# A change to a kernel

A Trainium2 kernel in Tile. Each change is traced through the code before it is run; then its result is given, and at the end why.

## The inputs

From the reference program:

~~~python
kernel_name = 'mk_flamingo_gated_d2_seqx_r4_4bfe82'
~~~

The reference program's inputs, by name, type and shape:

~~~text
x: float32 [4, 1024, 256]
ctx_1024: float32 [4, 77, 256]
mask_BxS2_bf0: bool [4, 77]
g_xattn: float32 [2]
g_ffn: float32 [2]
L0_xattn_Wq_c: float32 [256, 256]
L0_xattn_bq_c: float32 [256]
L0_xattn_Wk_s: float32 [256, 256]
L0_xattn_bk_s: float32 [256]
L0_xattn_Wv_s: float32 [256, 256]
L0_xattn_bv_s: float32 [256]
L0_xattn_Wq_s: float32 [256, 256]
L0_xattn_bq_s: float32 [256]
L0_xattn_Wk_c: float32 [256, 256]
L0_xattn_bk_c: float32 [256]
L0_xattn_Wv_c: float32 [256, 256]
L0_xattn_bv_c: float32 [256]
L0_xattn_Wg: float32 [256, 512]
L0_xattn_bg: float32 [256]
L0_ffn_Wr: float32 [256, 8]
L0_ffn_Wi: float32 [8, 256, 256]
L0_ffn_Wo: float32 [8, 256, 256]
L1_xattn_W: float32 [256, 256]
L1_xattn_b: float32 [256]
L1_ffn_w1_w: float32 [1024, 256]
L1_ffn_w1_s: float32 [1024]
L1_ffn_w2_w: float32 [1024, 256]
L1_ffn_w2_s: float32 [1024]
L1_ffn_h1_w: float32 [1024, 1024]
L1_ffn_h1_s: float32 [1024]
L1_ffn_h2_w: float32 [1024, 1024]
L1_ffn_h2_s: float32 [1024]
L1_ffn_w3_w: float32 [256, 1024]
L1_ffn_w3_s: float32 [256]
~~~

## The kernel

This version passes the check below. Lines that stand in the diff are not repeated here, as marked.

~~~python
from contextlib import ExitStack
import concourse.bass as bass
import concourse.tile as tile
from concourse import mybir
# ... lines 5 to 10 stand in the diff
AX = mybir.AxisListType
P = 128
NB, S, D = 4, 1024, 256
L = 77
NL = NB * L
E = 8
HID = 1024
DK = D // P
HK = HID // P
T4 = 4
TOK = T4 * P
NBLK = NB * S // TOK
PER_B = S // TOK
EPS = 1e-5
BIASES = ["L0_xattn_bk_s", "L0_xattn_bv_s", "L0_xattn_bq_s", "L0_xattn_bv_c", "L0_xattn_bq_c",
          "L0_xattn_bk_c", "L1_xattn_b"]
SCALES = ["L1_ffn_w1_s", "L1_ffn_w2_s", "L1_ffn_h1_s", "L1_ffn_h2_s"]
COL = {n: DK * i for i, n in enumerate(BIASES)}
COL |= {n: DK * len(BIASES) + HK * i for i, n in enumerate(SCALES)}
NCOL = DK * len(BIASES) + HK * len(SCALES)
@with_exitstack
# ... lines 32 to 54 stand in the diff
        return vecs[:, COL[name] + i : COL[name] + i + 1]
    x = [const.tile([P, T4, D], F32, tag=f"x{i}", name=f"x{i}") for i in range(NBLK)]
    def load_x(i):
# ... lines 58 to 96 stand in the diff
        nc.vector.tensor_reduce(sm, s, AX.X, ALU.add)
        rc = small.tile([P, T4], F32, tag="rc", name=f"rc_{name}")
# ... lines 99 to 128 stand in the diff
    load_x(1)
    wqT = square("Wq_sT")
# ... lines 131 to 156 stand in the diff
            pp = ps(f"p_{name}_{j}")[:, :NL]
            mm(pp, [(w[:, k, j * P : (j + 1) * P], src[:, k, :]) for k in range(DK)])
            if bias is None:
                nc.scalar.copy(o[:, j, :], pp)
            elif relu:
                nc.vector.tensor_scalar(o[:, j, :], pp, col(bias, j), 0.0, ALU.add, ALU.max)
# ... lines 163 to 293 stand in the diff
            return v.unsqueeze(2).to_broadcast([P, T4, E])
        def first_of(v, tag):
            m = new(f"{tag}m", 1)
            nc.vector.tensor_reduce(m, v, AX.X, ALU.max)
            eq = new(f"{tag}e")
            nc.vector.tensor_tensor(eq, v, wide(m), ALU.is_equal)
            nc.vector.tensor_tensor(
                eq, eq, rank.unsqueeze(1).to_broadcast([P, T4, E]), ALU.mult
            )
            nc.vector.tensor_reduce(m, eq, AX.X, ALU.max)
            nc.vector.tensor_tensor(eq, eq, wide(m), ALU.is_equal)
            return eq
        lg, mx = new("lg"), new("lm", 1)
        nc.vector.tensor_reduce(mx, pl, AX.X, ALU.max)
        nc.vector.tensor_tensor(lg, pl, wide(mx), ALU.subtract)
        one = first_of(lg, "f1")
        rest = new("rest")
        nc.vector.scalar_tensor_tensor(rest, one, -3.0e38, lg, ALU.mult, ALU.add)
        two = first_of(rest, "f2")
        w, sm, rc = new("w"), new("ws", 1), new("wr", 1)
        nc.scalar.activation(w, lg, AF.Exp)
        nc.vector.tensor_reduce(sm, w, AX.X, ALU.add)
        nc.vector.reciprocal(rc, sm)
        nc.vector.tensor_tensor(one, one, two, ALU.add)
        nc.vector.tensor_tensor(w, w, one, ALU.mult)
        nc.vector.tensor_tensor(w, w, wide(rc), ALU.mult)
        state["b", i] = xnT, w
    def b_back(i):
        xnT, w = state.pop(("b", i))
# ... lines 323 to 399 stand in the diff
            expert_weights(e)
        if b + 1 < NB:
            a_front(b + 1)
# ... lines 403 to 431 stand in the diff
    pos = (np.arange(S, dtype=f) + f(0.5)) * f(L / S) - f(0.5)
    pos = np.clip(pos, f(0.0), f(L - 1))
    lo = np.floor(pos).astype(np.int32)
    hi = np.minimum(lo + 1, L - 1)
    w = (pos - lo.astype(f)).astype(f)
    m = np.zeros((L, S), f)
    np.add.at(m, (lo, np.arange(S)), f(1.0) - w)
    np.add.at(m, (hi, np.arange(S)), w)
    return m
def kernel(**inputs):
    import numpy as np
    import concourse.bacc as bacc
    from concourse.bass_utils import run_bass_kernel_spmd
    v = {k: np.asarray(i) for k, i in inputs.items()}
    def columns(name):
        return v[name].reshape(-1, P).T
    arrays = {
        "x": v["x"].reshape(NB * S, D),
# ... lines 450 to 455 stand in the diff
        "interp": _interp_matrix(),
        "Wk_sT": v["L0_xattn_Wk_s"].T,
        "Wq_c": v["L0_xattn_Wq_c"],
        "Wq_sT": v["L0_xattn_Wq_s"].T,
        "Wk_c": v["L0_xattn_Wk_c"],
        "Wv_sT": v["L0_xattn_Wv_s"].T,
        "Wv_cT": v["L0_xattn_Wv_c"].T,
        "WgT": v["L0_xattn_Wg"].T,
        "L0_ffn_WiT": v["L0_ffn_Wi"].transpose(0, 2, 1),
        "L1_xattn_WT": v["L1_xattn_W"].T,
    }
    for n in ("L0_xattn_bv_s", "L0_xattn_bv_c", "L0_xattn_bg", "L0_ffn_Wr", "L0_ffn_Wo",
              "L1_ffn_w3_s"):
        arrays[n] = v[n]
    for n in ("w1_w", "w2_w", "h1_w", "h2_w", "w3_w"):
        arrays[f"L1_ffn_{n}T"] = v[f"L1_ffn_{n}"].T
    nc = bacc.Bacc("TRN2", target_bir_lowering=False, num_devices=1)
    fed, aps = {}, {}
    for name, arr in arrays.items():
        arr = np.ascontiguousarray(arr)
        fed[f"in_{name}"] = arr
        aps[name] = nc.dram_tensor(
            f"in_{name}", arr.shape, mybir.dt.from_np(arr.dtype), kind="ExternalInput"
        ).ap()
    o = nc.dram_tensor("out_x", (NB * S, D), F32, kind="ExternalOutput").ap()
    with tile.TileContext(nc) as tc:
        flamingo(tc, aps, o)
    r = run_bass_kernel_spmd(nc, [fed], core_ids=[0])
    return r.results[0]["out_x"].reshape(NB, S, D)
~~~

## The check

Each version is built for the chip and then run in the instruction-level simulator with its race detector on. The run must end, and the outputs must be finite and agree with the reference within bounds. A version can fail by a data race, a semaphore race, a deadlock, NaN or inf, wrong values, a read of memory that it has not written, or a refusal by the build. The simulator fills memory that was never written with NaN and refuses most reads of bytes that still belong to an earlier tile. Tile gives a tile its slot at its first write; tiles of one tag take their slots in the order in which the code first writes them, while other ready work may be reordered; a deadlock over slots is found when the kernel is built. The race detector takes semaphore waits and drains, with what follows from them, as order. Queue order serves between TensorE's matmuls and transposes, except in the row-tile case below; on another engine it does not order a compute instruction's write after an earlier compute instruction's read, whatever the distance. It also counts as data races, when nothing orders them, two engines on one PSUM bank and 32-partition quadrant, reads included; two matmuls from different row tiles of one tiling mode into one bank and quadrant; and two Pool instructions in which different Q7 cores both read or both write the same 16 partitions, the cores being counted from each operand's start partition. A wait on an engine's compute instruction covers its earlier compute instructions. Most reads of SBUF or PSUM bytes last written under another tensor's name are refused, padding included.

## Change 1, to the kernel above

~~~diff
--- before.py
+++ after.py
@@ -5,6 +5,8 @@
 from concourse._compat import with_exitstack
 from concourse.masks import make_identity
 F32 = mybir.dt.float32
+F32R = mybir.dt.float32r
+I32 = mybir.dt.int32
 U8 = mybir.dt.uint8
 AF = mybir.ActivationFunctionType
 ALU = mybir.AluOpType
@@ -32,23 +34,28 @@
 def flamingo(ctx: ExitStack, tc: tile.TileContext, a: dict, out: bass.AP):
     nc = tc.nc
     const = ctx.enter_context(tc.tile_pool(name="const", bufs=1))
-    ln = ctx.enter_context(tc.tile_pool(name="ln", bufs=4))
     small = ctx.enter_context(tc.tile_pool(name="small", bufs=4))
-    hp = ctx.enter_context(tc.tile_pool(name="hp", bufs=2))
     psum = ctx.enter_context(tc.tile_pool(name="psum", bufs=8, space=bass.MemoryType.PSUM))
     def ps(name):
         return psum.tile([P, 512], F32, tag="ps", name=name)
     def mm(o, pairs):
         for i, (lhsT, rhs) in enumerate(pairs):
             nc.tensor.matmul(o, lhsT=lhsT, rhs=rhs, start=i == 0, stop=i == len(pairs) - 1)
+    def mm3(o, pairs):
+        mm(o, [p for (lh, ll), (rh, rl) in pairs for p in ((lh, rh), (lh, rl), (ll, rh))])
+    def parts(pool, shape, tag, name, bufs=None):
+        kw = {} if bufs is None else {"bufs": bufs}
+        return tuple(
+            pool.tile(shape, F32R, tag=f"{tag}{s}", name=f"{name}{s}", **kw) for s in "hl"
+        )
+    def both(pair, f):
+        return tuple(f(t) for t in pair)
     def over_free(v, n):
         return v.rearrange("(o d) -> o d", o=1).broadcast_to([n, v.shape[0]])
     def rows(t):
         return t.rearrange("(k p) o -> p k o", p=P)
     ident = const.tile([P, P], F32, name="ident")
     make_identity(nc, ident)
-    eps = const.tile([P, 1], F32, name="eps")
-    nc.gpsimd.memset(eps, EPS)
     vecs = const.tile([P, NCOL], F32, name="vecs")
     nc.sync.dma_start(out=vecs, in_=a["vecs"])
     def col(name, i):
@@ -58,39 +65,46 @@
         nc.sync.dma_start(
             out=x[i], in_=a["x"][i * TOK : (i + 1) * TOK].rearrange("(t p) d -> p t d", p=P)
         )
-    def layernorm(i, what):
+    def layernorm(ln, i, what, whole=False, rows_of=None):
         name = f"{what}_{i}"
         st = small.tile([P, T4, 6], F32, tag="st", name=f"st_{name}")
         mv = small.tile([P, T4, 2], F32, tag="mv", name=f"mv_{name}")
         for t in range(T4):
             nc.vector.bn_stats(out=st[:, t, :], in_=x[i][:, t, :])
             nc.vector.bn_aggr(out=mv[:, t, :], in_=st[:, t, :])
-        sd = small.tile([P, T4], F32, tag="sd", name=f"sd_{name}")
-        nc.scalar.activation(sd, mv[:, :, 1], AF.Sqrt, bias=eps)
         rs = small.tile([P, T4], F32, tag="rs", name=f"rs_{name}")
-        nc.vector.reciprocal(rs, sd)
-        xn = ln.tile([P, T4, D], F32, tag="xn", name=f"xn_{name}")
+        nc.vector.tensor_scalar(rs, mv[:, :, 1], EPS, -0.5, ALU.add, ALU.pow)
+        xn = (rows_of or ln).tile(
+            [P, T4, D], F32, tag="xn", name=f"xn_{name}", bufs=4 if rows_of else 1
+        )
         for t in range(T4):
             nc.vector.tensor_scalar(
                 xn[:, t, :], x[i][:, t, :], mv[:, t, 0:1], rs[:, t : t + 1],
                 ALU.subtract, ALU.mult,
             )
-        xnT = ln.tile([P, DK, TOK], F32, tag="xnT", name=f"xnT_{name}", bufs=3)
+        if whole:
+            xnT = ln.tile([P, DK, TOK], F32, tag="xnTh", name=f"xnT_{name}")
+        else:
+            xnT = parts(ln, [P, DK, TOK], "xnT", f"xnT_{name}")
         for k in range(DK):
             pt = ps(f"pt_{name}_{k}")
             for t in range(T4):
                 nc.tensor.transpose(
                     pt[:, t * P : (t + 1) * P], xn[:, t, k * P : (k + 1) * P], ident
                 )
-            nc.scalar.copy(xnT[:, k, :], pt)
+            if whole:
+                nc.scalar.copy(xnT[:, k, :], pt)
+            else:
+                hi, lo = xnT
+                nc.scalar.copy(hi[:, k, :], pt)
+                nc.vector.tensor_tensor(lo[:, k, :], pt, hi[:, k, :], ALU.subtract)
         return xn, xnT
-    def softmax(pool, scores, add, scale, name):
+    def softmax(pool, scores, scale, name):
         s = pool.tile([P, T4, L], F32, tag="sm", name=f"sm_{name}")
         mx = small.tile([P, T4], F32, tag="mx", name=f"mx_{name}")
-        nc.vector.tensor_tensor(s, scores, add.unsqueeze(1).to_broadcast([P, T4, L]), ALU.add)
-        nc.vector.tensor_reduce(mx, s, AX.X, ALU.max)
+        nc.vector.tensor_reduce(mx, scores, AX.X, ALU.max)
         nc.vector.tensor_tensor(
-            s, s, mx.unsqueeze(2).to_broadcast([P, T4, L]), ALU.subtract
+            s, scores, mx.unsqueeze(2).to_broadcast([P, T4, L]), ALU.subtract
         )
         nc.scalar.activation(s, s, AF.Exp, scale=scale)
         sm = small.tile([P, T4], F32, tag="sum", name=f"sum_{name}")
@@ -99,30 +113,48 @@
         nc.vector.reciprocal(rc, sm)
         nc.vector.tensor_tensor(s, s, rc.unsqueeze(2).to_broadcast([P, T4, L]), ALU.mult)
         return s
-    def attention_scores(xT, kT, b, name):
+    def attention(pool, xT, kT, b, add, scale, name):
+        sp = ps(f"sp_{name}")
+        mm3(sp[:L, :], [
+            (both(kT, lambda t: t[:, k, b * L : (b + 1) * L]), both(xT, lambda t: t[:, k, :]))
+            for k in range(DK)
+        ])
+        sT = pool.tile([L, TOK], F32, tag="sT", name=f"sT_{name}")
+        nc.scalar.activation(sT, sp[:L, :], AF.Identity, bias=add)
         sc = ps(f"sc_{name}")[:, : T4 * L].rearrange("p (t l) -> p t l", l=L)
         for t in range(T4):
-            mm(sc[:, t, :], [
-                (xT[:, k, t * P : (t + 1) * P], kT[:, k, b * L : (b + 1) * L]) for k in range(DK)
-            ])
-        return sc
+            nc.tensor.transpose(sc[:, t, :], sT[:, t * P : (t + 1) * P], ident[:L, :L])
+        return softmax(pool, sc, scale, name)
     def transposed(pool, att, name):
         pt = ps(f"pat_{name}")
         for t in range(T4):
             nc.tensor.transpose(pt[:L, t * P : (t + 1) * P], att[:, t, :], ident)
-        aT = pool.tile([L, TOK], F32, tag="aT", name=f"aT_{name}")
-        nc.scalar.copy(aT, pt[:L, :])
+        aT = parts(pool, [L, TOK], "aT", f"aT_{name}")
+        nc.scalar.copy(aT[0], pt[:L, :])
+        nc.vector.tensor_tensor(aT[1], pt[:L, :], aT[0], ALU.subtract)
         return aT
-    pool_a = ExitStack()
-    ca = pool_a.enter_context(tc.tile_pool(name="ca", bufs=1))
-    wa = pool_a.enter_context(tc.tile_pool(name="wa", bufs=2))
-    def load(pool, name, shape, src, eng=None):
-        t = pool.tile(shape, F32, name=name)
+    def load(pool, name, shape, src, eng=None, dt=F32):
+        t = pool.tile(shape, dt, name=name)
         (eng or nc.sync).dma_start(out=t, in_=src)
         return t
-    def square(name):
-        return load(ca, f"w_{name}", [P, DK, D], rows(a[name]))
-    ctxT = load(ca, "ctxT", [P, DK, NL], rows(a["ctxT"]))
+    def split(pool, src, name):
+        pair = parts(pool, list(src.shape), name, name)
+        nc.scalar.copy(pair[0], src)
+        nc.vector.tensor_tensor(pair[1], src, pair[0], ALU.subtract)
+        return pair
+    def opened(stack, name, bufs, side="right"):
+        return stack.enter_context(
+            tc.tile_pool(name=name, bufs=bufs, side=side, reuse_waits="tile")
+        )
+    upto_c, upto_b, upto_a, setup = ExitStack(), ExitStack(), ExitStack(), ExitStack()
+    cm = opened(upto_c, "cm", 1)
+    ln = opened(upto_c, "ln", 2)
+    cb_ = opened(upto_b, "cb_", 1)
+    ca = opened(upto_a, "ca", 1)
+    cs = opened(setup, "cs", 1)
+    def square(name, pool=None):
+        return load(pool or cs, f"w_{name}", [P, DK, D], rows(a[name]))
+    ctxT = load(cs, "ctxT", [P, DK, NL], rows(a["ctxT"]))
     wkT = square("Wk_sT")
     wq_c = square("Wq_c")
     load_x(0)
@@ -131,26 +163,29 @@
     wk_c = square("Wk_c")
     wvT = square("Wv_sT")
     wgT = load(ca, "wgT", [P, 2 * DK, D], rows(a["WgT"]))
-    wvcT = square("Wv_cT")
-    bvs_bc = load(ca, "bvs_bc", [L, D], over_free(a["L0_xattn_bv_s"], L))
+    wvcT = square("Wv_cT", ca)
+    bvs_bc = load(cs, "bvs_bc", [L, D], over_free(a["L0_xattn_bv_s"], L))
     bvc_bc = load(ca, "bvc_bc", [L, D], over_free(a["L0_xattn_bv_c"], L))
     bg_bc = load(ca, "bg_bc", [L, D], over_free(a["L0_xattn_bg"], L))
     gates = const.tile([P, 4], F32, name="gates")
     nc.sync.dma_start(out=gates[:, 0:2], in_=over_free(a["g_xattn"], P))
     nc.sync.dma_start(out=gates[:, 2:4], in_=over_free(a["g_ffn"], P))
-    interp = load(ca, "interp", [L, S], a["interp"])
+    interp = load(ca, "interp", [L, S], a["interp"], nc.gpsimd, F32R)
     for i in range(2, 4):
         load_x(i)
-    w1xT = load(const, "w1xT", [P, DK, D], rows(a["L1_xattn_WT"]))
-    wr = load(const, "wr", [P, DK, E], rows(a["L0_ffn_Wr"]))
-    mask = const.tile([P, NL], U8, name="mask")
+    w1x_raw = load(cs, "w1x_raw", [P, DK, D], rows(a["L1_xattn_WT"]))
+    wr_raw = load(cs, "wr_raw", [P, DK, E], rows(a["L0_ffn_Wr"]))
+    mask = cs.tile([P, NL], U8, name="mask")
     nc.sync.dma_start(out=mask, in_=over_free(a["mask"], P))
-    cv = load(const, "cv", [L, NB, D], a["ctx"].rearrange("b l d -> l b d"))
+    maskT = load(cs, "maskT", [L, NB], a["maskT"], dt=U8)
+    cv_raw = load(cs, "cv_raw", [L, NB, D], a["ctx"].rearrange("b l d -> l b d"))
     for i in range(4, NBLK):
         load_x(i)
     tg = const.tile([P, 4], F32, name="tg")
     nc.scalar.activation(tg, gates, AF.Tanh)
     GX0, GX1, GF0, GF1 = (tg[:, i : i + 1] for i in range(4))
+    gh = const.tile([P, 1], F32, name="gh")
+    nc.vector.tensor_scalar(gh, GX0, 0.5, None, ALU.mult)
     def context_proj(pool, w, src, name, bias=None, relu=False):
         o = pool.tile([P, DK, NL], F32, name=name)
         for j in range(DK):
@@ -163,131 +198,166 @@
             else:
                 nc.vector.tensor_scalar(o[:, j, :], pp, col(bias, j), None, ALU.add)
         return o
-    kT = context_proj(ca, wkT, ctxT, "kT", "L0_xattn_bk_s")
-    aT0 = context_proj(ca, wq_c, kT, "aT0")
-    qT = context_proj(ca, wqT, ctxT, "qT", "L0_xattn_bq_s")
-    bT0 = context_proj(ca, wk_c, qT, "bT0")
-    vT = context_proj(ca, wvT, ctxT, "vT", "L0_xattn_bv_s")
-    cb = ca.tile([P, NL], F32, name="cb")
-    pcb = ps("pcb")[:, :NL]
-    mm(pcb, [(col("L0_xattn_bq_c", k).to_broadcast([P, P]), kT[:, k, :]) for k in range(DK)])
-    nc.scalar.copy(cb, pcb)
-    dq = ca.tile([L, NB], F32, name="dq")
-    pdq = ps("pdq")
+    kT = context_proj(cs, wkT, ctxT, "kT", "L0_xattn_bk_s")
+    aT0 = split(ca, context_proj(cs, wq_c, kT, "aT0"), "aT0s")
+    qT = context_proj(cs, wqT, ctxT, "qT", "L0_xattn_bq_s")
+    bT0 = split(ca, context_proj(cs, wk_c, qT, "bT0"), "bT0s")
+    vT = context_proj(cs, wvT, ctxT, "vT", "L0_xattn_bv_s")
+    cb = ca.tile([L, 2 * NB], F32, name="cb")
+    pcb = ps("pcb")
     for b in range(NB):
-        mm(pdq[:L, b : b + 1],
-           [(qT[:, k, b * L : (b + 1) * L], col("L0_xattn_bk_c", k)) for k in range(DK)])
-    nc.scalar.copy(dq, pdq[:L, :NB])
-    vg = ca.tile([L, NB, 2 * D], F32, name="vg")
+        sl = slice(b * L, (b + 1) * L)
+        mm(pcb[:L, b : b + 1],
+           [(kT[:, k, sl], col("L0_xattn_bq_c", k)) for k in range(DK)])
+        mm(pcb[:L, NB + b : NB + b + 1],
+           [(qT[:, k, sl], col("L0_xattn_bk_c", k)) for k in range(DK)])
+    nc.scalar.copy(cb, pcb[:L, : 2 * NB])
+    vg = parts(ca, [L, NB, 2 * D], "vg", "vg")
     for b in range(NB):
         sl = slice(b * L, (b + 1) * L)
         pv = ps(f"pv_{b}")
         mm(pv[:L, :D], [(ctxT[:, k, sl], wvT[:, k, :]) for k in range(DK)])
-        tmp = wa.tile([L, D], F32, tag="tmp", name=f"v_{b}")
-        nc.vector.tensor_tensor(tmp, pv[:L, :D], bvs_bc, ALU.add)
-        nc.vector.tensor_scalar(vg[:, b, :D], tmp, GX0[:L], None, ALU.mult)
+        tmp = cs.tile([L, 2 * D], F32, tag="tmp", name=f"v_{b}")
+        nc.vector.tensor_tensor(tmp[:, :D], pv[:L, :D], bvs_bc, ALU.add)
+        nc.vector.tensor_scalar(tmp[:, :D], tmp[:, :D], gh[:L], None, ALU.mult)
         pg = ps(f"pg1_{b}")
         mm(pg[:L, :D], [(vT[:, k, sl], wgT[:, k, :]) for k in range(DK)])
-        nc.scalar.copy(vg[:, b, D:], pg[:L, :D])
+        nc.scalar.copy(tmp[:, D:], pg[:L, :D])
+        nc.scalar.copy(vg[0][:, b, :], tmp)
+        nc.vector.tensor_tensor(vg[1][:, b, :], tmp, vg[0][:, b, :], ALU.subtract)
+    w1x = split(cm, w1x_raw, "w1x")
+    ypT = split(cm, context_proj(cs, w1x_raw, ctxT, "ypT", "L1_xattn_b", relu=True), "ypTs")
+    mf = cs.tile([P, NL], F32, name="mf")
+    nc.vector.tensor_copy(mf, mask)
+    every = cs.tile([P, NB], F32, name="every")
+    nc.vector.tensor_reduce(every, mf.rearrange("p (b l) -> p b l", l=L), AX.X, ALU.min)
+    nc.vector.tensor_scalar(every, every, -3.0e38, -3.0e38, ALU.mult, ALU.add)
+    mb = cm.tile([L, NB], F32, name="mb")
+    nc.vector.tensor_copy(mb, maskT)
+    nc.vector.tensor_tensor(mb, mb, every[:L], ALU.mult)
+    nc.vector.tensor_scalar(cv_raw, cv_raw, GX1[:L], None, ALU.mult)
+    cv = split(cm, cv_raw, "cv")
+    rank = cb_.tile([P, E], F32, name="rank")
+    for e in range(E):
+        nc.gpsimd.memset(rank[:, e : e + 1], float(E - e))
+    wr = split(cb_, wr_raw, "wr")
+    we = parts(cb_, [P, DK, E, D], "we", "we")
+    setup.close()
+    wa = opened(upto_a, "wa", 2)
+    xa = opened(upto_a, "xa", 4)
     SC0 = 1.0 / 16.0
     state = {}
     def a_front(b):
-        xns, xnTs, atts = [], [], []
-        s2 = wa.tile([L, S], F32, tag="s2", name=f"s2_{b}")
+        xns, atts, p2s = [], [], []
+        m2 = small.tile([L, PER_B], F32, tag="m2", name=f"m2_{b}")
         for j in range(PER_B):
-            xn, xnT = layernorm(b * PER_B + j, "a")
-            sc = attention_scores(xnT, aT0, b, f"a_{b}_{j}")
+            xn, xnT = layernorm(ln, b * PER_B + j, "a", rows_of=xa)
+            atts.append(attention(wa, xnT, aT0, b, cb[:, b : b + 1], SC0, f"a_{b}_{j}"))
             p2 = ps(f"p2_{b}_{j}")
-            mm(p2[:L, :], [(bT0[:, k, b * L : (b + 1) * L], xnT[:, k, :]) for k in range(DK)])
-            atts.append(softmax(wa_sm, sc, cb[:, b * L : (b + 1) * L], SC0, f"a_{b}_{j}"))
-            nc.vector.tensor_scalar(
-                s2[:, j * TOK : (j + 1) * TOK], p2[:L, :], dq[:, b : b + 1], None, ALU.add
+            mm3(p2[:L, :], [
+                (both(bT0, lambda t: t[:, k, b * L : (b + 1) * L]),
+                 both(xnT, lambda t: t[:, k, :])) for k in range(DK)
+            ])
+            nc.vector.tensor_reduce(m2[:, j : j + 1], p2[:L, :], AX.X, ALU.max)
+            p2s.append(p2)
+            xns.append(xn)
+        dq = cb[:, NB + b : NB + b + 1]
+        n2 = small.tile([L, 1], F32, tag="n2", name=f"n2_{b}")
+        nc.vector.tensor_reduce(n2, m2, AX.X, ALU.max)
+        nc.vector.tensor_tensor(n2, n2, dq, ALU.add)
+        nc.vector.tensor_tensor(n2, dq, n2, ALU.subtract)
+        nc.vector.tensor_scalar(n2, n2, SC0, None, ALU.mult)
+        t2 = small.tile([L, PER_B], F32, tag="t2", name=f"t2_{b}")
+        s2 = wa.tile([L, S], F32, tag="s2", name=f"s2_{b}", bufs=1)
+        for j in range(PER_B):
+            nc.scalar.activation(
+                s2[:, j * TOK : (j + 1) * TOK], p2s[j][:L, :], AF.Exp, bias=n2, scale=SC0,
+                accum_out=t2[:, j : j + 1],
             )
-            xns.append(xn)
-        m2 = small.tile([L, 1], F32, tag="m2", name=f"m2_{b}")
-        nc.vector.tensor_reduce(m2, s2, AX.X, ALU.max)
-        n2 = small.tile([L, 1], F32, tag="n2", name=f"n2_{b}")
-        nc.vector.tensor_scalar(n2, m2, -SC0, None, ALU.mult)
-        t2 = small.tile([L, 1], F32, tag="t2", name=f"t2_{b}")
-        nc.scalar.activation(s2, s2, AF.Exp, bias=n2, scale=SC0, accum_out=t2)
         r2 = small.tile([L, 1], F32, tag="r2", name=f"r2_{b}")
-        nc.vector.reciprocal(r2, t2)
-        nc.vector.tensor_scalar(s2, s2, r2, None, ALU.mult)
-        state["a", b] = xns, atts, s2
+        nc.vector.tensor_reduce(r2, t2, AX.X, ALU.add)
+        nc.vector.reciprocal(r2, r2)
+        state["a", b] = xns, atts, s2, r2
     def a_back(b):
-        xns, atts, s2 = state.pop(("a", b))
+        xns, atts, s2, r2 = state.pop(("a", b))
         nt = PER_B * T4
-        s2T = wa.tile([P, nt, L], F32, tag="s2T", name=f"s2T_{b}")
+        s2T = wa.tile([P, nt, L], F32, tag="s2T", name=f"s2T_{b}", bufs=1)
         for j in range(PER_B):
             pt = ps(f"ps2T_{b}_{j}")[:, : T4 * L].rearrange("p (t l) -> p t l", l=L)
             for t in range(T4):
                 c = (j * T4 + t) * P
                 nc.tensor.transpose(pt[:, t, :], s2[:, c : c + P], ident[:L, :L])
             nc.scalar.copy(s2T[:, j * T4 : (j + 1) * T4, :], pt)
-        uT = wa.tile([P, DK, L], F32, tag="uT", name=f"uT_{b}")
+        def turned(src, name):
+            pt = ps(f"p_{name}")
+            for k in range(DK):
+                nc.tensor.transpose(
+                    pt[:, k * L : (k + 1) * L], src[:, k * P : (k + 1) * P], ident[:L, :L]
+                )
+            o = wa.tile([P, DK, L], F32, tag="turned", name=name)
+            nc.scalar.copy(o, pt[:, : DK * L].rearrange("p (k l) -> p k l", l=L))
+            return o
         pu = ps(f"pu_{b}")
-        for k in range(DK):
-            mm(pu[:, k * L : (k + 1) * L],
-               [(xns[t // T4][:, t % T4, k * P : (k + 1) * P], s2T[:, t, :]) for t in range(nt)])
-        nc.scalar.copy(uT, pu[:, : DK * L].rearrange("p (k l) -> p k l", l=L))
+        mm(pu[:L, :D], [(s2T[:, t, :], xns[t // T4][:, t % T4, :]) for t in range(nt)])
+        u = wa.tile([L, D], F32, tag="u", name=f"u_{b}", bufs=1)
+        nc.vector.tensor_scalar(u, pu[:L, :D], r2, None, ALU.mult)
+        uT = turned(u, f"uT_{b}")
         pr = ps(f"pr_{b}")
         mm(pr[:L, :D], [(uT[:, k, :], wvcT[:, k, :]) for k in range(DK)])
-        row = wa.tile([L, D], F32, tag="tmp", name=f"row_{b}")
+        row = wa.tile([L, D], F32, tag="row", name=f"row_{b}", bufs=1)
         nc.vector.tensor_tensor(row, pr[:L, :D], bvc_bc, ALU.add)
-        rg = wa.tile([L, D], F32, tag="rg", name=f"rg_{b}")
-        nc.vector.tensor_scalar(rg, row, GX0[:L], None, ALU.mult)
-        ng = wa.tile([L, 2 * D], F32, tag="ng", name=f"ng_{b}")
-        nc.vector.tensor_scalar(ng[:, :D], rg, -1.0, None, ALU.mult)
-        rT = wa.tile([P, DK, L], F32, tag="rT", name=f"rT_{b}")
-        pc = ps(f"pc_{b}")
-        for j in range(DK):
-            mm(pc[:, j * L : (j + 1) * L],
-               [(wvcT[:, k, j * P : (j + 1) * P], uT[:, k, :]) for k in range(DK)])
-            nc.vector.tensor_scalar(
-                rT[:, j, :], pc[:, j * L : (j + 1) * L], col("L0_xattn_bv_c", j), None, ALU.add
-            )
+        ng = wa.tile([L, 2 * D], F32, tag="tmp", name=f"ng_{b}")
+        nc.vector.tensor_scalar(ng[:, :D], row, gh[:L], -1.0, ALU.mult, ALU.mult)
+        rT = turned(row, f"rT_{b}")
         pg = ps(f"pg2_{b}")
         mm(pg[:L, :D], [(rT[:, k, :], wgT[:, DK + k, :]) for k in range(DK)])
         nc.vector.tensor_tensor(ng[:, D:], pg[:L, :D], bg_bc, ALU.add)
+        ngs = parts(wa, [L, 2 * D], "ng", f"ngs_{b}", bufs=1)
+        nc.scalar.copy(ngs[0], ng)
+        nc.vector.tensor_tensor(ngs[1], ng, ngs[0], ALU.subtract)
         for j in range(PER_B):
             i = b * PER_B + j
             aT = transposed(wa, atts[j], f"a_{i}")
-            gate = wa.tile([P, T4, D], F32, tag="gate", name=f"gate_{i}")
             for t in range(T4):
                 c = slice((j * T4 + t) * P, (j * T4 + t + 1) * P)
+                pa = ps(f"pa_{i}_{t}")
+                tc_ = slice(t * P, (t + 1) * P)
                 if t % 2 == 0:
                     pb = ps(f"pb_{i}_{t}")
                 sub = pb[:, (t % 2) * D : (t % 2 + 1) * D]
-                mm(sub, [(interp[:, c], rg)])
-                pa = ps(f"pa_{i}_{t}")
-                mm(pa, [(aT[:, t * P : (t + 1) * P], vg[:, b, :]), (interp[:, c], ng)])
-                g = gate[:, t, :]
-                nc.scalar.activation(g, pa[:, D:], AF.Sigmoid)
-                nc.vector.tensor_tensor(g, g, pa[:, :D], ALU.mult)
-                nc.vector.tensor_tensor(g, g, sub, ALU.add)
-            nc.gpsimd.tensor_tensor(x[i], x[i], gate, ALU.add)
-    we = hp.tile([P, DK, E, D], F32, tag="h", name="we")
+                mm(sub, [(interp[:, c], s[:, :D]) for s in ngs])
+                mm(pa, [(aT[0][:, tc_], vg[0][:, b, :]), (aT[0][:, tc_], vg[1][:, b, :]),
+                        (aT[1][:, tc_], vg[0][:, b, :])] + [(interp[:, c], s) for s in ngs])
+                g = wa.tile([P, D], F32, tag="gate", name=f"gate_{i}_{t}")
+                nc.scalar.activation(g, pa[:, D:], AF.Tanh, scale=0.5)
+                nc.vector.scalar_tensor_tensor(g, g, 1.0, pa[:, :D], ALU.add, ALU.mult)
+                nc.vector.scalar_tensor_tensor(g, sub, -2.0, g, ALU.mult, ALU.add)
+                nc.gpsimd.tensor_tensor(x[i][:, t, :], x[i][:, t, :], g, ALU.add)
     def expert_weights(e):
-        wiT = wa.tile([P, DK, D], F32, tag="wiT", name=f"wiT_{e}")
+        wiT = wa.tile([P, DK, D], F32, tag="wiT", name=f"wiT_{e}", bufs=1)
         nc.sync.dma_start(out=wiT, in_=rows(a["L0_ffn_WiT"][e]))
-        wo = wa.tile([P, DK, D], F32, tag="wo", name=f"wo_{e}")
+        wo = wa.tile([P, DK, D], F32, tag="wo", name=f"wo_{e}", bufs=1)
         nc.sync.dma_start(out=wo, in_=rows(a["L0_ffn_Wo"][e]))
         pw = ps(f"pw_{e}")
         for j in range(DK):
             mm(pw[:, j * D : (j + 1) * D],
                [(wiT[:, k, j * P : (j + 1) * P], wo[:, k, :]) for k in range(DK)])
-        for j in range(DK):
-            nc.vector.tensor_scalar(
-                we[:, j, e, :], pw[:, j * D : (j + 1) * D], GF0, None, ALU.mult
-            )
-    rank = const.tile([P, E], F32, name="rank")
-    for e in range(E):
-        nc.gpsimd.memset(rank[:, e : e + 1], float(E - e))
+        w = wa.tile([P, DK, D], F32, tag="wef", name=f"wef_{e}", bufs=1)
+        nc.vector.tensor_scalar(
+            w, pw.rearrange("p (j d) -> p j d", d=D), GF0, None, ALU.mult
+        )
+        nc.scalar.copy(we[0][:, :, e, :], w)
+        nc.vector.tensor_tensor(we[1][:, :, e, :], w, we[0][:, :, e, :], ALU.subtract)
     def b_front(i):
-        _, xnT = layernorm(i, "b")
+        _, xnT = layernorm(ln, i, "b")
+        pl8 = ps(f"pl8_{i}")
+        mm3(pl8[:E, :], [(both(wr, lambda t: t[:, k, :]), both(xnT, lambda t: t[:, k, :]))
+                         for k in range(DK)])
+        l8 = small.tile([E, TOK], F32, tag="l8", name=f"l8_{i}", bufs=1)
+        nc.scalar.copy(l8, pl8[:E, :])
         pl = ps(f"pl_{i}")[:, : T4 * E].rearrange("p (t e) -> p t e", e=E)
         for t in range(T4):
-            mm(pl[:, t, :], [(xnT[:, k, t * P : (t + 1) * P], wr[:, k, :]) for k in range(DK)])
+            nc.tensor.transpose(pl[:, t, :], l8[:, t * P : (t + 1) * P], ident[:E, :E])
         def new(tag, n=E):
             return small.tile([P, T4, n] if n > 1 else [P, T4], F32, tag=tag, name=f"{tag}_{i}")
         def wide(v):
@@ -323,77 +393,143 @@
         for t in range(T4):
             for e in range(0, E, 2):
                 pe = ps(f"pe_{i}_{t}_{e}")
-                mm(pe, [(xnT[:, k, t * P : (t + 1) * P],
-                         we[:, k, e : e + 2, :].rearrange("p e d -> p (e d)"))
-                        for k in range(DK)])
+                mm3(pe, [(both(xnT, lambda v: v[:, k, t * P : (t + 1) * P]),
+                          both(we, lambda v: v[:, k, e : e + 2, :].rearrange("p e d -> p (e d)")))
+                         for k in range(DK)])
                 for f in range(2):
                     nc.vector.scalar_tensor_tensor(
                         x[i][:, t, :], pe[:, f * D : (f + 1) * D],
                         w[:, t, e + f : e + f + 1], x[i][:, t, :], ALU.mult, ALU.add,
                     )
-    ypT = context_proj(const, w1xT, ctxT, "ypT", "L1_xattn_b", relu=True)
-    mb = const.tile([P, NL], F32, name="mb")
-    nc.vector.tensor_copy(mb, mask)
-    by_batch = mb.rearrange("p (b l) -> p b l", l=L)
-    every = const.tile([P, NB], F32, name="every")
-    nc.vector.tensor_reduce(every, by_batch, AX.X, ALU.min)
-    nc.vector.tensor_scalar(every, every, -3.0e38, -3.0e38, ALU.mult, ALU.add)
-    nc.vector.tensor_tensor(
-        by_batch, by_batch, every.unsqueeze(2).to_broadcast([P, NB, L]), ALU.mult
-    )
-    nc.vector.tensor_scalar(cv, cv, GX1[:L], None, ALU.mult)
     def c_front(i):
         b = i // PER_B
-        _, xnT = layernorm(i, "c")
-        xpT = wc.tile([P, DK, TOK], F32, tag="xpT", name=f"xpT_{i}")
+        _, xnT = layernorm(ln, i, "c")
+        xpT = parts(wc, [P, DK, TOK], "xpT", f"xpT_{i}", bufs=1)
         for j in range(DK):
             px = ps(f"px_{i}_{j}")
-            mm(px, [(w1xT[:, k, j * P : (j + 1) * P], xnT[:, k, :]) for k in range(DK)])
-            nc.scalar.activation(xpT[:, j, :], px, AF.Relu, bias=col("L1_xattn_b", j))
-        sc = attention_scores(xpT, ypT, b, f"c_{i}")
-        state["c", i] = softmax(wc, sc, mb[:, b * L : (b + 1) * L], 1.0, f"c_{i}")
+            mm3(px, [(both(w1x, lambda v: v[:, k, j * P : (j + 1) * P]),
+                      both(xnT, lambda v: v[:, k, :])) for k in range(DK)])
+            f = wc.tile([P, TOK], F32, tag="xpf", name=f"xpf_{i}_{j}")
+            nc.scalar.activation(f, px, AF.Relu, bias=col("L1_xattn_b", j))
+            nc.vector.tensor_copy(xpT[0][:, j, :], f)
+            nc.vector.tensor_tensor(xpT[1][:, j, :], f, xpT[0][:, j, :], ALU.subtract)
+        state["c", i] = attention(wc, xpT, ypT, b, mb[:, b : b + 1], 1.0, f"c_{i}")
     def c_back(i):
+        b = i // PER_B
         aT = transposed(wc, state.pop(("c", i)), f"c_{i}")
         for t in range(0, T4, 2):
             po = ps(f"pco_{i}_{t}").rearrange("p (t d) -> p t d", d=D)
             for f in range(2):
-                mm(po[:, f, :], [(aT[:, (t + f) * P : (t + f + 1) * P], cv[:, i // PER_B, :])])
+                c = slice((t + f) * P, (t + f + 1) * P)
+                mm3(po[:, f, :], [(both(aT, lambda v: v[:, c]), both(cv, lambda v: v[:, b, :]))])
             nc.vector.tensor_tensor(x[i][:, t : t + 2, :], x[i][:, t : t + 2, :], po, ALU.add)
-    def d_front(i):
-        state["d", i] = layernorm(i, "d")[1]
-    def d_back(i):
-        xnT = state.pop(("d", i))
-        h = hp.tile([P, HK, TOK], F32, tag="h", name=f"h0_{i}")
+    weights = {"w1": (DK, HID), "w2": (DK, HID), "h1": (HK, HID), "h2": (HK, HID), "w3": (HK, D)}
+    order = ("w1", "w2", "w3", "h1", "h2")
+    wsrc = {n: rows(a[f"L1_ffn_{n}_wT"]) for n in weights}
+    fw = {}
+    CH = 1024
+    def ffn_weight(n):
+        ks, o = weights[n]
+        fw[n] = wf.tile([P, ks, o], F32R, name=n)
+        nc.gpsimd.dma_start(out=fw[n], in_=wsrc[n])
+        step = CH // o
+        for k in range(0, ks, step):
+            raw = wraw.tile([P, step, o], F32, tag="raw", name=f"raw_{n}_{k}")
+            nc.sync.dma_start(out=raw, in_=wsrc[n][:, k : k + step, :])
+            nc.vector.tensor_tensor(
+                bits, bits, raw.rearrange("p k o -> p (k o)").bitcast(I32), ALU.bitwise_or
+            )
+    def low_bits():
+        w = CH
+        while w > 1:
+            w //= 2
+            nc.vector.tensor_tensor(
+                bits[:, :w], bits[:, :w], bits[:, w : 2 * w], ALU.bitwise_or
+            )
+        nc.vector.tensor_scalar(bits[:, 0:1], bits[:, 0:1], 0xFFF, None, ALU.bitwise_and)
+        f = const.tile([P, 2], F32, name="wider")
+        nc.vector.tensor_copy(f[:, 0:1], bits[:, 0:1])
+        nc.vector.tensor_scalar(f[:, 0:1], f[:, 0:1], 0.0, None, ALU.is_gt)
+        nc.gpsimd.memset(f[:, 1:2], 1.0)
+        pw = ps("pwider")
+        mm(pw[:1, :1], [(f[:, 0:1], f[:, 1:2])])
+        flag = const.tile([1, 1], I32, name="flag")
+        nc.vector.tensor_copy(flag, pw[:1, :1])
+        return nc.values_load(flag[:1, :1], min_val=0, max_val=P)
+    def finish(i, t, po, s3=None):
+        y = wd.tile([P, 2, D], F32, tag="y", name=f"y_{i}_{t}")
+        nc.vector.tensor_tensor(y, po, s3.unsqueeze(1).to_broadcast([P, 2, D]), ALU.mult)
+        nc.vector.tensor_tensor(y, y, x[i][:, t : t + 2, :], ALU.add)
+        r = i * TOK + t * P
+        nc.sync.dma_start(
+            out=out[r : r + 2 * P].rearrange("(t p) d -> p t d", p=P), in_=y
+        )
+    def d_two_passes(i, xnT):
+        def halves(f, o, name):
+            hi, lo = parts(hp, [P, TOK], "h", name)
+            nc.vector.tensor_copy(hi, f)
+            nc.vector.tensor_tensor(lo, f, hi, ALU.subtract)
+            return hi, lo
+        h = []
         for o in range(HK):
             osl = slice(o * P, (o + 1) * P)
-            p1 = ps(f"p1_{i}_{o}")
-            mm(p1, [(w1[:, k, osl], xnT[:, k, :]) for k in range(DK)])
-            p2 = ps(f"p2f_{i}_{o}")
-            mm(p2, [(w2[:, k, osl], xnT[:, k, :]) for k in range(DK)])
-            s = wd.tile([P, TOK], F32, tag="silu", name=f"silu_{i}_{o}")
+            p1, p2 = ps(f"p1_{i}_{o}"), ps(f"p2f_{i}_{o}")
+            for p, n in ((p1, "w1"), (p2, "w2")):
+                mm(p, [(fw[n][:, k, osl], v[:, k, :]) for k in range(DK) for v in xnT])
+            s = wd.tile([P, TOK], F32, tag="act", name=f"silu_{i}_{o}")
             nc.scalar.activation(s, p1, AF.Silu, scale=col("L1_ffn_w1_s", o))
             nc.vector.scalar_tensor_tensor(
-                h[:, o, :], p2, col("L1_ffn_w2_s", o), s, ALU.mult, ALU.mult
+                s, p2, col("L1_ffn_w2_s", o), s, ALU.mult, ALU.mult
             )
-        for n, (w, sc) in enumerate(((h1, "L1_ffn_h1_s"), (h2, "L1_ffn_h2_s"))):
-            g = hp.tile([P, HK, TOK], F32, tag="h", name=f"h{n + 1}_{i}")
+            h.append(halves(s, o, f"h0_{i}_{o}"))
+        for n in ("h1", "h2"):
+            g = []
             for o in range(HK):
-                ph = ps(f"ph_{i}_{n}_{o}")
-                mm(ph, [(w[:, k, o * P : (o + 1) * P], h[:, k, :]) for k in range(HK)])
-                nc.scalar.activation(g[:, o, :], ph, AF.Gelu, scale=col(sc, o))
+                ph = ps(f"p{n}_{i}_{o}")
+                mm(ph, [(fw[n][:, k, o * P : (o + 1) * P], v) for k in range(HK) for v in h[k]])
+                s = wd.tile([P, TOK], F32, tag="act", name=f"{n}_{i}_{o}")
+                nc.scalar.activation(s, ph, AF.Gelu, scale=col(f"L1_ffn_{n}_s", o))
+                g.append(halves(s, o, f"{n}s_{i}_{o}"))
             h = g
         for t in range(0, T4, 2):
             po = ps(f"pdo_{i}_{t}").rearrange("p (t d) -> p t d", d=D)
             for f in range(2):
                 c = slice((t + f) * P, (t + f + 1) * P)
-                mm(po[:, f, :], [(h[:, k, c], w3[:, k, :]) for k in range(HK)])
-            nc.vector.tensor_tensor(x[i][:, t : t + 2, :], x[i][:, t : t + 2, :], po, ALU.add)
-            r = i * TOK + t * P
-            nc.sync.dma_start(
-                out=out[r : r + 2 * P].rearrange("(t p) d -> p t d", p=P),
-                in_=x[i][:, t : t + 2, :],
+                mm(po[:, f, :], [(v[:, c], fw["w3"][:, k, :]) for k in range(HK) for v in h[k]])
+            finish(i, t, po, s3)
+    def d_whole(i, xnT):
+        def stream(n, o):
+            w = wd.tile([P, weights[n][0], P], F32, tag="stream", name=f"{n}w_{i}_{o}", bufs=4)
+            nc.sync.dma_start(out=w, in_=wsrc[n][:, :, o * P : (o + 1) * P])
+            return w
+        h = hp.tile([P, HK, TOK], F32, tag="h", name=f"h0_{i}")
+        for o in range(HK):
+            p1, p2 = ps(f"p1_{i}_{o}"), ps(f"p2f_{i}_{o}")
+            for p, n in ((p1, "w1"), (p2, "w2")):
+                w = stream(n, o)
+                mm(p, [(w[:, k, :], xnT[:, k, :]) for k in range(DK)])
+            s = wd.tile([P, TOK], F32, tag="act", name=f"silu_{i}_{o}")
+            nc.scalar.activation(s, p1, AF.Silu, scale=col("L1_ffn_w1_s", o))
+            nc.vector.scalar_tensor_tensor(
+                h[:, o, :], p2, col("L1_ffn_w2_s", o), s, ALU.mult, ALU.mult
             )
-    wa_sm = pool_a.enter_context(tc.tile_pool(name="wa_sm", bufs=4))
+        for n in ("h1", "h2"):
+            g = hp.tile([P, HK, TOK], F32, tag="h", name=f"{n}_{i}")
+            for o in range(HK):
+                w = stream(n, o)
+                ph = ps(f"p{n}_{i}_{o}")
+                mm(ph, [(w[:, k, :], h[:, k, :]) for k in range(HK)])
+                nc.scalar.activation(g[:, o, :], ph, AF.Gelu, scale=col(f"L1_ffn_{n}_s", o))
+            h = g
+        w3 = [stream("w3", o) for o in range(DK)]
+        for t in range(0, T4, 2):
+            po = ps(f"pdo_{i}_{t}").rearrange("p (t d) -> p t d", d=D)
+            for f in range(2):
+                c = slice((t + f) * P, (t + f + 1) * P)
+                for o in range(DK):
+                    mm(po[:, f, o * P : (o + 1) * P],
+                       [(h[:, k, c], w3[o][:, k, :]) for k in range(HK)])
+            finish(i, t, po, s3)
     a_front(0)
     for b in range(NB):
         for e in range(b * E // NB, (b + 1) * E // NB):
@@ -403,29 +539,42 @@
         else:
             b_front(0)
         a_back(b)
-    pool_a.close()
-    wf = ctx.enter_context(tc.tile_pool(name="wf", bufs=1))
-    w1 = load(wf, "w1", [P, DK, HID], rows(a["L1_ffn_w1_wT"]))
-    w2 = load(wf, "w2", [P, DK, HID], rows(a["L1_ffn_w2_wT"]))
-    w3 = load(wf, "w3", [P, HK, D], rows(a["L1_ffn_w3_wT"]))
-    h1 = load(wf, "h1", [P, HK, HID], rows(a["L1_ffn_h1_wT"]))
-    with tc.tile_pool(name="wc", bufs=2) as wc:
-        s3 = load(wc, "s3", [P, D], over_free(a["L1_ffn_w3_s"], P))
-        nc.vector.tensor_scalar(s3, s3, GF1, None, ALU.mult)
-        nc.gpsimd.tensor_tensor(w3, w3, s3.unsqueeze(1).to_broadcast([P, HK, D]), ALU.mult)
-        for i in range(NBLK):
-            b_front(i + 1) if i + 1 < NBLK else c_front(0)
-            b_back(i)
-        for i in range(NBLK):
-            c_front(i + 1) if i + 1 < NBLK else d_front(0)
-            c_back(i)
-    wh = ctx.enter_context(tc.tile_pool(name="wh", bufs=1))
-    wd = ctx.enter_context(tc.tile_pool(name="wd", bufs=2))
-    h2 = load(wh, "h2", [P, HK, HID], rows(a["L1_ffn_h2_wT"]))
+    upto_a.close()
+    wf = opened(ctx, "wf", 1, "left")
+    wraw = opened(upto_b, "wraw", 2)
+    bits = cm.tile([P, CH], I32, name="bits")
+    nc.gpsimd.memset(bits, 0)
+    s3 = load(const, "s3", [P, D], over_free(a["L1_ffn_w3_s"], P))
+    nc.vector.tensor_scalar(s3, s3, GF1, None, ALU.mult)
+    for n in ("w1", "w2", "w3", "h1"):
+        ffn_weight(n)
     for i in range(NBLK):
         if i + 1 < NBLK:
-            d_front(i + 1)
-        d_back(i)
+            b_front(i + 1)
+        b_back(i)
+    upto_b.close()
+    wf = opened(ctx, "wf2", 1, "left")
+    wc = wraw = opened(upto_c, "wc", 2)
+    ffn_weight("h2")
+    wider = low_bits()
+    c_front(0)
+    for i in range(NBLK):
+        if i + 1 < NBLK:
+            c_front(i + 1)
+        c_back(i)
+    upto_c.close()
+    with tc.If(wider == 0) as cmp:
+        with tc.tile_pool(name="hp", bufs=2 * HK) as hp, tc.tile_pool(name="wd", bufs=3) as wd, tc.tile_pool(name="ld", bufs=1) as ld:
+            nxt = layernorm(ld, 0, "d")[1]
+            for i in range(NBLK):
+                cur = nxt
+                d_two_passes(i, cur)
+                if i + 1 < NBLK:
+                    nxt = layernorm(ld, i + 1, "d")[1]
+    with cmp.Else():
+        with tc.tile_pool(name="hp", bufs=2) as hp, tc.tile_pool(name="wd", bufs=3) as wd, tc.tile_pool(name="le", bufs=2) as ld:
+            for i in range(NBLK):
+                d_whole(i, layernorm(ld, i, "e", whole=True)[1])
 def _interp_matrix():
     import numpy as np
     f = np.float32
@@ -450,6 +599,7 @@
         "ctx": v["ctx_1024"],
         "ctxT": v["ctx_1024"].reshape(NL, D).T,
         "mask": v["mask_BxS2_bf0"].reshape(NL),
+        "maskT": v["mask_BxS2_bf0"].T,
         "g_xattn": v["g_xattn"],
         "g_ffn": v["g_ffn"],
         "vecs": np.concatenate([columns(n) for n in BIASES + SCALES], axis=1),
~~~

### Trace

1. The diff in order.
 - F32R and I32 are added. The pools `ln` and `hp` leave the outer scope.
 - `mm3` and `parts` work on high/low F32R pairs.
 - `layernorm` takes a pool, uses `ALU.pow`, and gives `xn` 1 or 4 buffers.
 - `attention` computes scores as [L, TOK], adds a bias and transposes back. `softmax` now takes its tile "sm" from the passed pool.
 - Setup pools `cm`, `ln`, `cb_`, `ca`, `cs` open on the right side. Setup products are split into pairs.
 - `a_front`/`a_back`: `s2` has 1 buffer, `xa` has 4, and the gate uses Tanh. `we` becomes a pair.
 - `b_front` adds `l8`. The c functions use pairs.
 - The d part loads weights as F32R through gpsimd, ORs their raw bits, and branches with `tc.If` between `d_two_passes` and `d_whole`.
 - `maskT` is added to the inputs.

2. Layernorm operands. `rs` is (var + EPS) to the power -0.5. VectorE reads `mv` in SBUF, variance is non-negative and EPS is 1e-5, so no zero base occurs. `hi` is written by `nc.scalar.copy(hi[:, k, :], pt)`, then VectorE reads `pt` and `hi`. There is one PSUM input, and Tile orders the two engines on the bank. This closes.

3. Attention shapes. `sp[:L, :]` is 77 by 512 fp32, which is one bank. The bias `cb[:, b : b + 1]` is [77, 1], written by `nc.scalar.copy(cb, pcb[:L, : 2 * NB])`. The four transposes back fill 4 * 77 = 308 columns of one bank. All operands start at partition 0.

4. Can "sm" deadlock? `wa` has 2 buffers, while `a_front(1)` precedes `a_back(0)` in the code. The tiles for b=0 hold both slots, so the first tile for b=1 waits for the transposes of `atts[0]` in `a_back(0)`. The PSUM held meanwhile is `sc_a_1_0`, `p2_1_0`, `sc_a_1_1`, `p2_1_1`: four of eight banks. `a_back(0)` takes `ps2T`, `pu`, the turned tiles, `pr` and `pg2` in code order, each freed by the copy or VectorE instruction that reads it, so four banks suffice. Its transposes of `s2_0` free the single `s2` slot, and `transposed` frees "sm". No other tag in `a_back(0)` waits on `a_front(1)`: "tmp", "turned", "aT" and "gate" are not used in the front. `xa` holds 2 + 2 row tiles. The middle trip, b=1, repeats this. On the last trip `b_front(0)` uses `ln` tiles whose slots are free. This closes.

5. b and c lifetimes. `xnT` has 2 buffers per half, and at most blocks i and i+1 live together. In c, "sm" needs 2 and has 2. `xpT` has 1 buffer, and its reader `sp` comes before the next front. No cycle appears.

6. Pool nesting. `setup.close()` removes `cs`, the topmost on the right. `upto_a` closes `xa`, `wa`, `ca`; `upto_b` closes `wraw`, `cb_`; `upto_c` closes `wc`, `ln`, `cm`. The order is last in, first out. `bits` is last read in `low_bits`, before `cm` closes.

7. Space at the a phase, in bytes.
 - `const`: x is 8 * 4096 = 32768, `ident` 512, `vecs` 184 padded to 192, `s3` 1024, and small ones (`gates`, `tg`, `gh`, `wider`, `flag`) 160, giving 34656.
 - `small`: st 96 and nine tags of 32 give 384. The router tags are five of 128 (lg, f1e, rest, f2e, w) and five of 32, giving 800. So 4 * 1184 = 4736, plus `l8` 2048, gives 6784.
 - `cm`: 4096 + 4928 + 32 + 8192 + 4096 = 21344. `ln`: 4096 + 16384 = 20480. `cb_`: 32 + 128 + 32768 = 32928.
 - `ca`: 4096 + 2048 + 1024 + 1024 + 4096 + 4928 + 4928 + 32 + 16384 = 38560.
 - `wa`: 2496 + 4096 + 8192 + 4096 + 2464 + 1280 + 1024 + 1024 + 4096 + 4096 + 2048 + 6144 = 41056. `xa`: 16384.
 - The sum is 212192. The Trainium skill's SBUF page gives 224 KiB less a 16 KiB descriptor scratch, about 208 KiB or 212992 bytes. The phase fits by about 800 bytes.

8. Space at the c phase. Left: 34656 + 6784, `wf` 57344 (w1 8192, w2 8192, w3 8192, h1 32768), `wf2` 32768, giving 131552. Right: `cm` 21344, `ln` 20480, `wc` 2496 + 4096 + 8192 + 8192 + 4096 + 8192 = 35264. The sum is 208640, which fits.

9. Does the first branch of the `If` fit? The right side is empty and the left still holds 131552, since `wf` and `wf2` were opened on `ctx`.
 - `hp` opens with `bufs=2 * HK`, which is 16. `parts(hp, [P, TOK], "h", name)` makes two tags, "hh" and "hl", each of 512 * 4 = 2048 bytes. That is 16 * 2 * 2048 = 65536.
 - `wd` has 3 buffers of "act" (2048) and "y" (2 * 256 * 4 = 2048): 12288.
 - `ld` has `xn` 4096, "xnTh" 4096, "xnTl" 4096: 12288.
 - The branch needs 90112, and the sum is 221664 bytes. Against 212992 it is over by 8672.

10. Test of that sum. Could fewer slots be counted? Each block makes 8 `h0`, 8 `h1` and 8 `h2` tiles per tag, 24 in all, so all 16 slots are real. Could `const` shrink? The eight x tiles are read by `layernorm` and `finish`. Taking only x, the five weights, `hp`, `wd` and `ld` gives 32768 + 57344 + 32768 + 65536 + 12288 + 12288 = 212992, the whole budget before `ident`, `vecs`, `s3` and all of `small`. Padding cannot lower this.

11. The Else branch. `hp` is 2 * 16384 = 32768. `wd` is 12288 plus "stream" 4 * 4096 = 16384. `le` is 4096 + 8192. The sum is 131552 + 73728 = 205280, which fits alone. Only the two-pass branch exceeds.

12. Weighing. The orderings examined close, and the nearest hazard among them, the two "sm" slots, is freed by `transposed`. The space excess in the two-pass branch does not depend on any schedule and is met while the kernel is being built, before any value exists. The forecast is a refusal for lack of SBUF space when `hp`, `wd` and `ld` are placed; the remaining doubt is the exact size of the reserve.

Verdict before the run: the build refuses it (chance of passing: 14 in 100).

### Result

The version was refused by the build.

~~~text
ValueError: Not enough space for pool "ld" with 12 kb per partition, max_allocated=0 in MemoryType.SB. There was 3.375 kb per partition left
  Pool allocated at kernel.py:567
  line 632, in kernel: flamingo(tc, aps, o)
~~~

## Trying a fix

Step 9 found this: pool "ld" asks 12 kb (12288 bytes) with 3.375 kb left, so 8832 bytes must go. Step 10's 16 "h" slots can be 15, because `g[7]` follows the last matmuls on `h[0]`; "y" can share "act".

~~~diff
--- before.py
+++ after.py
@@ -458,5 +458,5 @@
         return nc.values_load(flag[:1, :1], min_val=0, max_val=P)
     def finish(i, t, po, s3=None):
-        y = wd.tile([P, 2, D], F32, tag="y", name=f"y_{i}_{t}")
+        y = wd.tile([P, 2, D], F32, tag="act", name=f"y_{i}_{t}")
         nc.vector.tensor_tensor(y, po, s3.unsqueeze(1).to_broadcast([P, 2, D]), ALU.mult)
         nc.vector.tensor_tensor(y, y, x[i][:, t : t + 2, :], ALU.add)
@@ -565,5 +565,5 @@
     upto_c.close()
     with tc.If(wider == 0) as cmp:
-        with tc.tile_pool(name="hp", bufs=2 * HK) as hp, tc.tile_pool(name="wd", bufs=3) as wd, tc.tile_pool(name="ld", bufs=1) as ld:
+        with tc.tile_pool(name="hp", bufs=2 * HK - 1) as hp, tc.tile_pool(name="wd", bufs=3) as wd, tc.tile_pool(name="ld", bufs=1) as ld:
             nxt = layernorm(ld, 0, "d")[1]
             for i in range(NBLK):
~~~

Sharing "act" frees 3 * 2048 = 6144 bytes and one slot less in "hh" and "hl" frees 4096, together 10240 against 8832 missing. The new slot wait in "hh" and "hl" is that the eighth tile of a stage takes the first tile of the stage before, whose last matmul precedes it, so no cycle forms there. The Else branch only shrinks. A deadlock in the a phase or a fault in the branch itself could still have been hidden. Chance of passing: 72 in 100.

The patched version was refused by the build.

~~~text
DOES NOT COMPILE: (TensorScalarPtr: I-329)Source Kernel "kernel:"File "kernel.py",line 76 [INTERNAL_ERROR] [NCC_IXCG864] ISA check failed
 6# 0x000055F82E8DC59B in bin/walrus_driver
[cut]
~~~

### A second try, on top of the first

The first fault is gone: pool "ld" is placed, and the refusal now comes from code generation. It names a TensorScalarPtr, I-329, at line 76 of kernel.py, with NCC_IXCG864, "ISA check failed"; the rest is cut. Counted from the hunk that starts at line 65, line 76 is the `rs` line with `EPS, -0.5, ALU.add, ALU.pow`, which change 1 put in place of a Sqrt activation and `nc.vector.reciprocal`. The message names no field. Other `tensor_scalar` lines use add, mult, max and subtract, and only this one uses `ALU.pow`, so the power is the likely illegal part. A repair must give 1/sqrt(var + EPS) without it. Adding EPS on VectorE, then Sqrt and reciprocal in place in `rs`, needs no `eps` or `sd` tile. No other printed line has `ALU.pow`.

~~~diff
--- before.py
+++ after.py
@@ -74,5 +74,7 @@
             nc.vector.bn_aggr(out=mv[:, t, :], in_=st[:, t, :])
         rs = small.tile([P, T4], F32, tag="rs", name=f"rs_{name}")
-        nc.vector.tensor_scalar(rs, mv[:, :, 1], EPS, -0.5, ALU.add, ALU.pow)
+        nc.vector.tensor_scalar(rs, mv[:, :, 1], EPS, None, ALU.add)
+        nc.scalar.activation(rs, rs, AF.Sqrt)
+        nc.vector.reciprocal(rs, rs)
         xn = (rows_of or ln).tile(
             [P, T4, D], F32, tag="xn", name=f"xn_{name}", bufs=4 if rows_of else 1
~~~

Each of the three instructions has a form that the passing kernel or another printed line already uses, and Tile orders the two engines on `rs`. No tile is added, so the space total stays. The argument of Sqrt is at least about 1e-5. The risk is a second refusal by code generation, most likely at the int32 `ALU.bitwise_and` with 0xFFF, or a bound missed by the rounded F32R pairs, neither of which has yet been tested. Chance of passing: 69 in 100.

The patched version passed the check.

The run confirms that both refusals are gone, in the simulator and not on a chip. Which field of the `ALU.pow` instruction was illegal stays untested. The patch cures both faults. It gives up the separate "y" slots, one "h" slot per half and the VectorE-only root. Try 2's list "add, mult, max and subtract" is false: `low_bits` also has `tensor_scalar` lines with `ALU.bitwise_and` and `ALU.is_gt`.

## Why change 1 failed

The space rule is the message's: a pool must fit what the pools still open have left. Before the change one `h` tile of 16384 bytes held a stage in full precision, in two slots. High and low halves double that to 65536 with 16 slots per tag.

A second fault stood behind it. An instruction must also pass code generation's ISA check, and the one line with `ALU.pow` did not. That rule too comes only from its message, and the field at fault is not shown. The old Sqrt activation and reciprocal had kept the kernel clear of it. With the line replaced and all else kept, the version passed.

On a chip. The build refuses this version, so no program exists and nothing reaches a chip.

The trace in hindsight. The forecast of a refusal for space was right, and steps 9 and 10 decided it. Step 10's "all 16 slots are real" is false as a need: 15 passed, since `g[7]` is written after the last matmuls on `h[0]`. Step 1 is wrong that `softmax` "now" takes "sm" from the passed pool: it did so before, from `wa_sm` or `wc`. The limit of 212992 in steps 7, 9 and 10 is 160 too high by the message, which gives 209376 + 3456 = 212832. So step 7's "about 800 bytes" is 640, and step 9's "over by 8672" is 8832. What takes the 160 bytes is not printed. Step 2 closed on the value of the power and never asked whether the instruction is legal; the first try's run refused it. The slot orders of steps 4 and 5 are borne out by the patched version, which passed. Step 4 calls b=1 the middle trip, but `NB` is 4, so b=2 is a middle trip too.

To carry over. When a change adds tiles, tags or slots, or keeps a pool open longer, add up every pool open at each phase, the long-lived `small` pool included, and multiply the bytes of each tag, those that a helper such as `parts` creates included, by its `bufs`. Ask of an operation new to the kernel whether it is legal, and not only whether its values are sound.
